# A change to a kernel

A Trainium2 kernel in raw Bass. Each change is traced through the code before it is run; then its result is given, and at the end why.

## The kernel

This version passes the check below. Parts that the changes do not touch are left out, as marked.

~~~python
from contextlib import ExitStack
import concourse.bass as bass
from concourse import mybir
F32 = mybir.dt.float32
I32 = mybir.dt.int32
U32 = mybir.dt.uint32
ALU = mybir.AluOpType
ACT = mybir.ActivationFunctionType
AX_X = mybir.AxisListType.X
P = 128
TILES = 8
SLOTS = 4
LAG = 2
WIN = 128
CHUNK = 256
PAD_DST = 8192
EPS = 1e-5
def gnn_kernel(nc, x, src, dst, w1, b1, gamma, beta, w2, b2, wl, bl, out):
    N, D = x.shape
    E = src.shape[0]
    HID = w1.shape[1]
    DH, HT = D // P, HID // P
    GE = TILES * P
    NG = -(-E // GE)
    TAIL = E - (NG - 1) * GE
    NWIN = -(-N // WIN)
    NCOL = max(N, NWIN * WIN) + WIN
    NB = -(-N // P)
    NCH = N // CHUNK
    REM = N - NCH * CHUNK
    BPC = CHUNK // P
    NP = NG // (2 * SLOTS)
    REST = 2 * (NP - LAG)
    assert NG % (2 * SLOTS) == 0 and NG <= P and NCH % 2 == 0 and 0 < REM <= P and D == 2 * P and HT % 2 == 0
    assert NCH - REST == 2
    assert N < PAD_DST - WIN
    x1_d = nc.dram_tensor("x1_d", (N, D), F32).ap()
    tables = [nc.dram_tensor(f"table{i}_d", (N, D), F32).ap() for i in range(2)]
    h_d = nc.dram_tensor("h_d", ((NCH + 1) * P, HT * CHUNK), F32).ap()
    with ExitStack() as ctx:
        def sb(name, shape, dt=F32):
            return ctx.enter_context(nc.sbuf_tensor(name, shape, dt))
        def sem(name):
            return ctx.enter_context(nc.semaphore(name))
        banks = [ctx.enter_context(nc.psum_tensor(f"bank{i}", [P, 512], F32)) for i in range(8)]
        iota = sb("iota", [P, P])
        iota1 = sb("iota1", [P, P])
        iotap = sb("iotap", [P, 1])
        ident = sb("ident", [P, P])
        before = sb("before", [NG, NG])
        ones = sb("ones", [P, 1])
# ... lines 52 to 58 stand in the diff
        bias_bc = sb("bias_bc", [P, 4, D])
        idx = sb("idx", [P, NG, TILES], I32)
        rel = sb("rel", [P, NG + 1, TILES])
        dst1 = sb("dst1", [P, NG, TILES])
        ctl = sb("ctl", [1, NG, 4], I32)
        early = sb("early", [1, 1], I32)
        least = sb("least", [1, NG])
        late = sb("late", [1, 3, NG])
        acc = sb("acc", [P, DH, NCOL])
        degrow = sb("degrow", [1, NCOL])
        ring = sb("ring", [P, SLOTS, TILES, D])
# ... lines 70 to 75 stand in the diff
        degroot = sb("degroot", [P, NB])
        dinv = sb("dinv", [P, NB])
        stats = sb("stats", [P, HT, NCH + 1, 6])
        bnmv = sb("bnmv", [P, HT, 2])
        bntmp = sb("bntmp", [P, 3, HT])
        bnscale = sb("bnscale", [P, HT])
        bnbias = sb("bnbias", [P, HT])
        xs = sb("xs", [P, 2, BPC, D])
        x1s = sb("x1s", [P, 2, BPC, D])
        ts = sb("ts", [P, 2, BPC, D])
        hs = sb("hs", [P, 2, HT, CHUNK])
        us = sb("us", [P, 2, DH, CHUNK])
        yt = sb("yt", [P, BPC, D])
        lnst = sb("lnst", [P, BPC, 6])
# ... lines 90 to 105 stand in the diff
        s_ptr = sem("s_ptr")
        s_idx = sem("s_idx")
        s_wtp = sem("s_wtp")
        s_wtc = sem("s_wtc")
        s_xl = [sem(f"s_xl{i}") for i in range(2)]
        s_xt = sem("s_xt")
        s_own = sem("s_own")
        s_h = sem("s_h")
        s_stats = sem("s_stats")
        s_hs = sem("s_hs")
        s_hst = [sem(f"s_hst{i}") for i in range(2)]
        s_hl = [sem(f"s_hl{i}") for i in range(2)]
        s_degl = sem("s_degl")
        s_degt = sem("s_degt")
        s_deg = sem("s_deg")
        s_rt = sem("s_rt")
        s_apart = sem("s_apart")
        aggs = [{
            "idxbuf": sem(f"s_idxbuf{a}"),
            "rows": [sem(f"s_rows{a}_{q}") for q in range(SLOTS)],
            "hot": sem(f"s_hot{a}"),
            "sum": sem(f"s_sum{a}"),
            "acc": sem(f"s_acc{a}"),
            "hotx": sem(f"s_hotx{a}"), "sumx": sem(f"s_sumx{a}"), "accx": sem(f"s_accx{a}"),
        } for a in range(4)]
        dense = [{
            "chunk": sem(f"s_chunk{a}"),
            "relu": sem(f"s_relu{a}"),
            "y": sem(f"s_y{a}"),
            "v": sem(f"s_v{a}"),
            "std": sem(f"s_std{a}"),
            "xl": [sem(f"s_dxl{a}_{i}") for i in range(2)],
            "st": [sem(f"s_st{a}_{i}") for i in range(2)],
            "tt": sem(f"s_tt{a}"),
            "self": sem(f"s_self{a}"),
# ... lines 141 to 146 stand in the diff
        def wait(eng, s, n):
            if not isinstance(n, int) or n > 0:
                eng.wait_ge(s, n)
        def wait_apart(eng, s, n):
            wait(eng, s, n)
            if not isinstance(n, int):
                eng.sem_inc(s_apart)
        def order(eng, s):
            n = [0]
            def step(ins):
                n[0] += 1
                ins.then_inc(s, 1)
                eng.wait_ge(s, n[0])
            return step
# ... lines 161 to 174 stand in the diff
                for u in range(2):
                    retire(u, u, 0, both * (LAG + 1) - behind)
            with eng.Fori(LAG + 1, NP) as i:
                for u in range(2):
                    some(i, range(u * SLOTS, (u + 1) * SLOTS))
                    with if_early(eng, True):
                        retire(i * 2 + (u - 2 * LAG), u, i - LAG, i * both + ((u + 1) * SLOTS - behind))
            with if_early(eng, False):
                for u in range(2):
                    retire(u, u, 0, NG)
                with eng.Fori(1, REST // 2) as i:
                    for u in range(2):
                        retire(i * 2 + u, u, i, NG)
            rest()
        LAST = [(NCH - 2, 0, CHUNK, NCH // 2 - 1), (NCH - 1, 1, CHUNK, NCH // 2 - 1), (NCH, 0, REM, NCH // 2)]
        def chunks(eng, body):
            for u in range(2):
                body(u, u, CHUNK, 0)
            with eng.Fori(1, NCH // 2) as i:
# ... lines 194 to 199 stand in the diff
            return [(b, min(P, n - b * P)) for b in range(-(-n // P))]
        def rows_of(t, c, n):
            v = t[bass.ds(c * CHUNK, n), :]
            return v.rearrange("(b p) d -> p b d", p=P) if n == CHUNK else v
        def tile_of(buf, u, n):
            return buf[:, u, :, :] if n == CHUNK else buf[0:n, u, 0, :]
        def halves(bank, n):
            return bank[:, :].rearrange("p (h n) -> p h n", h=DH)[:, :, 0:n]
        def hidden_at(c):
            return h_d[bass.ds(c * P, P), :]
        def stored(eng, a, per):
            eng.wait_ge(dense[a]["st"][0], 16 * per * (NCH // 2 + 1))
            eng.wait_ge(dense[a]["st"][1], 16 * per * (NCH // 2))
# ... lines 213 to 225 stand in the diff
                sp.dma_start(bias_bc[:, i, :], v.rearrange("(a n) -> a n", a=1).to_broadcast([P, D])).then_inc(s_wts, 16)
            def store_hidden(c, u):
                sp.wait_ge(s_hs, c * HP + HP)
                sp.dma_start(hidden_at(c), hs[:, u, :, :].rearrange("p m n -> p (m n)")).then_inc(s_hst[u], 16)
# ... lines 230 to 239 stand in the diff
            sp.dma_start(deg[0:NB - 1, :], degrow[0:1, 0:full]).then_inc(s_degl, 16)
# ... lines 241 to 260 stand in the diff
            dense_io(3, x1_d, ((x1s, out),))
            stored(sp, 3, 1)
        @block.gpsimd
        def _(pool):
            first = TAIL // P * P
            pool.memset(src_i[:, first:GE], 0)
            pool.memset(dst_i[:, first:GE], PAD_DST).then_inc(s_const, 1)
            pool.memset(degrow[:, :], 0.0)
            pool.memset(deg[:, :], 0.0)
            for t, base, step, cm in ((iota, 0, 1, 0), (iota1, 1, 1, 0), (iotap, 0, 0, 1)):
                pool.iota(t[:, :], pattern=[[step, t.shape[1]]], base=base, channel_multiplier=cm,
                          allow_small_or_imprecise_dtypes=True)
            pool.iota(least[:, :], pattern=[[CHUNK, NG // SLOTS], [0, SLOTS]], base=(1 - 2 * LAG) * CHUNK,
                      channel_multiplier=0, allow_small_or_imprecise_dtypes=True)
            pool.memset(rel[:, NG, :], float(PAD_DST))
            pool.memset(ones[:, :], 1.0)
            pool.memset(eps[:, :], EPS).then_inc(s_const, 1)
            def gather(a, table):
                g = aggs[a]
                with pool.Fori(0, NG // SLOTS) as i:
                    for q in range(SLOTS):
                        k = i * SLOTS + q
                        pool.wait_ge(g["sum"], SUM0 + k + 1 - SLOTS)
                        wait_apart(pool, g["idxbuf"], k + 1)
                        for j in range(TILES):
                            at = bass.IndirectOffsetOnAxis(ap=idxbuf[:, q, j:j + 1].bitcast(U32), axis=0)
# ... lines 287 to 298 stand in the diff
            gather(2, tables[1])
            stored(pool, 2, 1)
# ... lines 301 to 314 stand in the diff
                wait(act, s_hst[u], i * 16)
                for pr in range(HP):
                    act.wait_ge(s_stats, c * HP + pr + 1)
                    act.copy(hs[:, u, 2 * pr:2 * pr + 2, 0:n],
                             banks[pr % 2][:, :].rearrange("p (e n) -> p e n", e=2)[:, :, 0:n]).then_inc(s_hs, 1)
            def take(a, c, u, n, need):
                d = dense[a]
                wait(act, d["y"], c - 1)
                wait_apart(act, aggs[a]["acc"], ACC0 + need)
                act.copy(us[:, u, :, 0:n], acc[:, :, cols(c, n)]).then_inc(d["chunk"], 1)
            def finish(a, c, u, n, i):
# ... lines 326 to 335 stand in the diff
                    act.copy(idxbuf[:, q, :], idx[:, k, :]).then_inc(g["idxbuf"], 1)
                def retire(c, u, i, need):
                    if a > 0:
                        take(a, c, u, CHUNK, need)
                    if not isinstance(c, int) or c > 0:
                        finish(a, c - 1, 1 - u, CHUNK, i if u else i - 1)
                def rest():
                    if a > 0:
                        take(a, *LAST[0][0:3], NG)
                    finish(a, REST - 1, 1, CHUNK, REST // 2 - 1)
                    if a > 0:
                        take(a, *LAST[1][0:3], NG)
                    finish(a, *LAST[0])
                    if a > 0:
# ... lines 350 to 390 stand in the diff
                    if j % 4 == 3:
                        ins.then_inc(s_ptr, 1)
            pe.matmul(banks[6][0:1, 0:NG], gcol[:, 0:1], ident[0:NG, 0:NG], start=True, stop=True)
            pe.matmul(banks[6][0:1, P:P + NG], gcol[:, 3:4], ident[0:NG, 0:NG], start=True, stop=True)
            pe.matmul(banks[6][0:1, 2 * P:2 * P + NG], gcol[:, 3:4], before[:, :], start=True, stop=True).then_inc(s_ptr, 1)
            pe.wait_ge(s_idx, 8)
            pe.wait_ge(s_wts, 16 * 12)
            for l in range(3):
# ... lines 399 to 413 stand in the diff
                                        start=(j == 0), stop=(j == TILES - 1))
                ins.then_inc(signal, 1)
            def transpose(buf, bank, u, n):
                for b, rows in blocks(n):
                    for h in range(DH):
                        at = h * CHUNK + b * P
                        ins = pe.transpose(bank[:, at:at + rows], buf[0:rows, u, b, h * P:(h + 1) * P],
                                           ident[0:rows, 0:rows])
                return ins
            def hidden(c, u, n, i):
                pe.wait_ge(s_xl[u], i * 16 + 16)
                transpose(xs, banks[2 + u], u, n).then_inc(s_xt, 1)
                pe.wait_ge(s_own, c + 1)
                for pr in range(HP):
                    wait(pe, s_hs, c * HP + pr - 1)
                    for e in range(2):
                        m = 2 * pr + e
                        for h in range(DH):
                            ins = pe.matmul(banks[pr % 2][:, e * CHUNK:e * CHUNK + n], w1_s[:, h, m * P:(m + 1) * P],
                                            acc[:, h, cols(c, n)], start=(h == 0), stop=(h == DH - 1))
                    ins.then_inc(s_h, 1)
            def transpose_rows(a, c, u, n):
                d = dense[a]
                pe.wait_ge(d["v"], c * STEPS[a] + STEPS[a])
                wait(pe, d["self"], c - 1 if a > 0 else c)
                transpose(ts, banks[u], u, n).then_inc(d["tt"], 1)
            def layer(a, c, u, n):
                d = dense[a]
                pe.wait_ge(d["chunk"], c + 1)
                wait(pe, d["v"], (c - 2) * STEPS[a] + 1)
                for b, rows in blocks(n):
                    for h in range(DH):
                        ins = pe.matmul(banks[2 + u][0:rows, b * D:(b + 1) * D], us[:, u, h, b * P:b * P + rows],
                                        wt_s[:, a - 1, h, :], start=(h == 0), stop=(h == DH - 1))
                ins.then_inc(d["y"], 1)
            def aggregate(a):
                g = aggs[a]
# ... lines 451 to 465 stand in the diff
                    else:
                        layer(a, c, u, CHUNK)
                        if a < 3:
                            transpose_rows(a, c, u, CHUNK)
                def rest():
                    if a == 0:
                        for chunk in LAST:
                            hidden(*chunk)
                        return
                    layer(a, *LAST[0][0:3])
                    layer(a, *LAST[1][0:3])
                    if a < 3:
                        transpose_rows(a, *LAST[0][0:3])
                    layer(a, *LAST[2][0:3])
                    if a < 3:
                        transpose_rows(a, *LAST[1][0:3])
                        transpose_rows(a, *LAST[2][0:3])
                passes(pe, group, retire, rest)
# ... lines 484 to 514 stand in the diff
            step(dve.tensor_reduce(gcol[:, 1:2], mask_f, AX_X, ALU.max))
            dve.tensor_scalar(rel_f, dst_f, gcol[:, 0:1], None, ALU.subtract)
# ... lines 517 to 527 stand in the diff
            dve.tensor_tensor(late[:, 0, :], least[:, :], banks[6][0:1, 0:NG], ALU.is_gt)
            dve.drain()
            dve.tensor_tensor(late[:, 1, :], late[:, 0, :], banks[6][0:1, P:P + NG], ALU.add)
            dve.drain()
            dve.tensor_reduce(late[:, 2, 0:1], late[:, 1, :], AX_X, ALU.max)
# ... lines 533 to 541 stand in the diff
                    dve.tensor_tensor(to, to, bank[0:1, DH * WIN:DH * WIN + WIN], ALU.add)
                to = acc[:, :, bass.ds(start, WIN)]
                return dve.tensor_tensor(to, to, bank[:, 0:DH * WIN].rearrange("p (h n) -> p h n", h=DH), ALU.add)
            def hidden(c, u, n, i, done):
                dve.wait_ge(s_xt, c + 1)
                dve.wait_ge(aggs[0]["acc"], ACC0 + done)
                to = acc[:, :, cols(c, n)]
                dve.tensor_tensor(to, to, halves(banks[2 + u], n), ALU.add).then_inc(s_own, 1)
                for pr in range(HP):
                    dve.wait_ge(s_h, c * HP + pr + 1)
                    for e in range(2):
                        ins = dve.bn_stats(stats[:, 2 * pr + e, c, :], banks[pr % 2][:, e * CHUNK:e * CHUNK + n])
                    ins.then_inc(s_stats, 1)
            def aggregate(a):
                g = aggs[a]
# ... lines 557 to 563 stand in the diff
                    hot_of(k + 1, (q + 1) % 2)
                    wait_apart(dve, g["acc"], ACC0 + k)
                    with dve.If(wide > 0):
                        done = dve.value_load(ctl[0:1, k, 2:3], min_val=0, max_val=NWIN * NG)
                        dve.scalar_tensor_tensor(out=relx[:, 0, :], in0=rel[:, k, :], scalar=float(WIN),
                                                 in1=dst1[:, k, :], op0=ALU.is_ge, op1=ALU.mult)
                        dve.drain()
                        dve.tensor_scalar(relx[:, 1, :], relx[:, 0, :], float(WIN), None, ALU.add)
                        dve.drain()
# ... lines 573 to 579 stand in the diff
                    dve.wait_ge(g["sum"], SUM0 + k + 1)
                    add(a, start, banks[5 + q % 2]).then_inc(g["acc"], 1)
                def retire(c, u, i, done):
# ... lines 583 to 598 stand in the diff
                r = slice(0, rows)
                bank = banks[2 + u][r, 0:nb * D].rearrange("p (b d) -> p b d", d=D)
                y = yt[r, 0:nb, :]
                at = [0]
# ... lines 603 to 612 stand in the diff
                    step(*[dve.scalar_tensor_tensor(out=yt[r, b, :], in0=bank[:, b, :], scalar=scale(b),
# ... lines 614 to 620 stand in the diff
                dve.wait_ge(d["xl"][u], i * 16 + 16)
# ... lines 622 to 638 stand in the diff
            step(dve.tensor_scalar(degsum[:, :], banks[4][:, 0:NB], 1.0, None, ALU.add))
            dve.wait_ge(s_rt, 1)
            step(dve.reciprocal(dinv[:, :], degroot[:, :]))
            dve.wait_ge(s_stats, HP * (NCH + 1))
            for m in range(HT):
                ins = dve.bn_aggr(bnmv[:, m, :], stats[:, m, :, :].rearrange("p c s -> p (c s)"))
            step(ins)
            dve.wait_ge(s_wtc, 4)
            dve.wait_ge(s_rt, 2)
            b1_c, gamma_c, beta_c = (bncol[:, i * HT:(i + 1) * HT] for i in range(3))
            step(dve.reciprocal(bntmp[:, 1, :], bntmp[:, 0, :]))
            step(dve.tensor_tensor(bnscale[:, :], bntmp[:, 1, :], gamma_c, ALU.mult))
            step(dve.tensor_tensor(bntmp[:, 0, :], bnmv[:, :, 0], b1_c, ALU.add))
# ... lines 652 to 658 stand in the diff
_INS = ['x', 'src', 'dst', 'L0_gnn_W1', 'L0_gnn_b1', 'L0_gnn_gamma', 'L0_gnn_beta', 'L0_gnn_W2', 'L0_gnn_b2',
        'L1_gnn_W1', 'L1_gnn_b1', 'L1_gnn_W2', 'L1_gnn_b2', 'L1_gnn_W3', 'L1_gnn_b3']
def kernel(**inputs):
    import numpy as _np
    import concourse.bacc as _bacc
    from concourse import mybir as _mybir
    from concourse.bass_utils import run_bass_kernel_spmd as _run
    nc = _bacc.Bacc("TRN2", target_bir_lowering=False, num_devices=1)
# ... lines 667 to 672 left out
    gnn_kernel(nc, t["x"], t["src"], t["dst"], t["L0_gnn_W1"], t["L0_gnn_b1"], t["L0_gnn_gamma"], t["L0_gnn_beta"],
# ... lines 674 to 677 left out
~~~

## The check

Each version is built for the chip and then run in the instruction-level simulator with its race detector on. The run must end, and the outputs must be finite and agree with the reference within bounds. A version can fail by a data race, a semaphore race, a deadlock, NaN or inf, wrong values, a read of memory that it has not written, or a refusal by the build. The simulator fills memory that was never written with NaN and refuses most reads of bytes that still belong to an earlier tile. The race detector takes semaphore waits and drains, with what follows from them, as order. Queue order serves between TensorE's matmuls and transposes, except in the row-tile case below; on another engine it does not order a compute instruction's write after an earlier compute instruction's read, whatever the distance. It also counts as data races, when nothing orders them, two engines on one PSUM bank and 32-partition quadrant, reads included; two matmuls from different row tiles of one tiling mode into one bank and quadrant; and two Pool instructions in which different Q7 cores both read or both write the same 16 partitions, the cores being counted from each operand's start partition. A wait on an engine's compute instruction covers its earlier compute instructions. Most reads of SBUF or PSUM bytes last written under another tensor's name are refused, padding included.

## Change 1, to the kernel above

~~~diff
--- before.py
+++ after.py
@@ -52,7 +52,6 @@
         eps = sb("eps", [P, 1])
         w1_s = sb("w1_s", [P, DH, HID])
         w2_s = sb("w2_s", [P, HT, D])
-        wraw = sb("wraw", [P, 3, DH, D])
         wt_s = sb("wt_s", [P, 3, DH, D])
         bnrow = sb("bnrow", [3 * HT, P])
         bncol = sb("bncol", [P, 3 * HT])
@@ -70,6 +69,7 @@
         idxbuf = sb("idxbuf", [P, SLOTS, TILES], I32)
         hot = sb("hot", [P, 2, TILES, WIN])
         hotx = sb("hotx", [P, TILES, WIN])
+        hotsum = sb("hotsum", [P, 3, WIN])
         relx = sb("relx", [P, 2, TILES])
         deg = sb("deg", [NB, P])
         degsum = sb("degsum", [P, NB])
@@ -90,16 +90,17 @@
         lnmv = sb("lnmv", [P, BPC, 2])
         lnstd = sb("lnstd", [P, BPC])
         lnrec = sb("lnrec", [P, BPC])
-        flat = ring[:, :, :, :].rearrange("p s t d -> p (s t d)")
-        def stage(i):
-            return flat[0:NG, i * GE:(i + 1) * GE]
-        dst_i, src_i = stage(0).bitcast(I32), stage(1).bitcast(I32)
-        dst_f, src_f, rel_f, dst1_f = stage(2), stage(3), stage(4), stage(5)
-        mask_f = stage(6)
+        spare = hs[0:NG, :, :, :].rearrange("p b m n -> p (b m n)")
+        dst_i, src_i = spare[:, 0:GE].bitcast(I32), spare[:, GE:2 * GE].bitcast(I32)
+        dst_f, src_f = spare[:, 2 * GE:3 * GE], spare[:, 3 * GE:4 * GE]
+        rel_f, dst1_f = (t[0:NG, :, :, :].rearrange("p s b d -> p (s b d)") for t in (x1s, ts))
+        mask_f = us[0:NG, :, :, :].rearrange("p s h n -> p (s h n)")
         gcol = sb("gcol", [NG, 6])
-        hT = flat[:, 0:2 * HT * CHUNK].rearrange("p (b m n) -> p b m n", b=2, m=HT)
+        wraw = [hotx[:, i * 4:i * 4 + 4, :].rearrange("p t w -> p (t w)").rearrange("p (h d) -> p h d", h=DH)
+                for i in range(2)] + [yt[:, :, :]]
+        hT = ring[:, :, :, :].rearrange("p s t d -> p (s t d)")[:, 0:2 * HT * CHUNK].rearrange("p (b m n) -> p b m n", b=2, m=HT)
         s_const = sem("s_const")
-        s_edge = sem("s_edge")
+        s_edge = [sem(f"s_edge{i}") for i in range(2)]
         s_wts = sem("s_wts")
         s_setup = sem("s_setup")
         s_edgef = sem("s_edgef")
@@ -141,6 +142,7 @@
         } for a in range(4)]
         STEPS = [7, 2, 2, 6]
         ADDED, NORMED = 2, 4
+        HOTS = [2, 1, 1, 1]
         HP = HT // 2
         SUM0, ACC0 = SLOTS, 2
         block = ctx.enter_context(nc.Block())
@@ -161,14 +163,17 @@
         def if_early(eng, want):
             flag = eng.value_load(early[0:1, 0:1], min_val=0, max_val=1)
             return eng.If(flag > 0) if want else eng.If(flag < 1)
-        def passes(eng, group, retire, rest, ahead=False):
+        def passes(eng, group, retire, rest, ahead=False, between=None):
             both = 2 * SLOTS
             behind = SLOTS if ahead else 0
             def some(i, gs):
                 for g in gs:
                     group(i * both + g, g % SLOTS, i * 2 + g // SLOTS)
             if ahead:
-                some(0, range(both))
+                some(0, range(SLOTS))
+                if between is not None:
+                    between()
+                some(0, range(SLOTS, both))
             with eng.Fori(1 if ahead else 0, LAG + 1) as i:
                 some(i, range(both))
             with if_early(eng, True):
@@ -194,6 +199,19 @@
                 for u in range(2):
                     body(i * 2 + u, u, CHUNK, i)
             body(NCH, 0, REM, NCH // 2)
+        def kept_first(eng, body):
+            body(0, NCH, 0, REM, 0)
+            body(1, NCH - 1, 1, CHUNK, 0)
+            for u in range(2):
+                body(2 + u, u, u, CHUNK, 1)
+            with eng.Fori(2, NCH // 2) as i:
+                for u in range(2):
+                    body(i * 2 + u, i * 2 + (u - 2), u, CHUNK, i)
+            body(NCH, NCH - 2, 0, CHUNK, NCH // 2)
+        def step_chunk(s):
+            if isinstance(s, int) and s < 2:
+                return (NCH, REM) if s == 0 else (NCH - 1, CHUNK)
+            return s - 2, CHUNK
         def cols(c, n):
             return bass.ds(c * CHUNK, n)
         def blocks(n):
@@ -213,13 +231,13 @@
         @block.sync
         def _(sp):
             sp.wait_ge(s_const, 1)
-            for t, e in ((dst_i, dst), (src_i, src)):
-                sp.dma_start(t[0:NG - 1, :], e[0:(NG - 1) * GE].rearrange("(g e) -> g e", e=GE)).then_inc(s_edge, 16)
-                sp.dma_start(t[NG - 1:NG, 0:TAIL], e[(NG - 1) * GE:E].rearrange("(a e) -> a e", a=1)).then_inc(s_edge, 16)
+            for t, e in ((src_i, src), (dst_i, dst)):
+                sp.dma_start(t[0:NG - 1, :], e[0:(NG - 1) * GE].rearrange("(g e) -> g e", e=GE)).then_inc(s_edge[t is dst_i], 16)
+                sp.dma_start(t[NG - 1:NG, 0:TAIL], e[(NG - 1) * GE:E].rearrange("(a e) -> a e", a=1)).then_inc(s_edge[t is dst_i], 16)
             sp.dma_start(w1_s[:, :, :], w1.rearrange("(h p) n -> p h n", p=P)).then_inc(s_wts, 16)
             sp.dma_start(w2_s[:, :, :], w2.rearrange("(m p) n -> p m n", p=P)).then_inc(s_wts, 16)
             for l in range(3):
-                sp.dma_start(wraw[:, l, :, :], wl[l].rearrange("(h p) n -> p h n", p=P)).then_inc(s_wts, 16)
+                sp.dma_start(wraw[l], wl[l].rearrange("(h p) n -> p h n", p=P)).then_inc(s_wts, 16)
             for i, v in enumerate((b1, gamma, beta)):
                 sp.dma_start(bnrow[i * HT:(i + 1) * HT, :], v.rearrange("(m p) -> m p", p=P)).then_inc(s_wts, 16)
             for i, v in enumerate((b2, *bl)):
@@ -230,10 +248,9 @@
             def hidden_io(c, u, n, i):
                 wait(sp, s_xt, c - 1)
                 sp.dma_start(tile_of(xs, u, n), rows_of(x, c, n)).then_inc(s_xl[u], 16)
-                if not isinstance(c, int) or c > 0:
+                if not isinstance(c, int) or 0 < c < NCH:
                     store_hidden(c - 1, 1 - u)
             chunks(sp, hidden_io)
-            store_hidden(NCH, 0)
             sp.wait_ge(aggs[0]["acc"], ACC0 + NG)
             sp.wait_ge(s_const, 2)
             full = (NB - 1) * P
@@ -241,20 +258,23 @@
             sp.dma_start(deg[NB - 1:NB, 0:N - full], degrow[0:1, full:N]).then_inc(s_degl, 16)
             def dense_io(a, source, stores):
                 d, K = dense[a], STEPS[a]
-                def load(c, u, n, i):
+                def body(s, c, u, n, i):
                     if source is not None:
-                        wait(sp, d["v"], (c - 2) * K + ADDED)
+                        wait(sp, d["v"], (s - 2) * K + ADDED)
                         sp.dma_start(tile_of(xs, u, n), rows_of(source, c, n)).then_inc(d["xl"][u], 16)
-                def store(c, u, n):
-                    sp.wait_ge(d["v"], c * K + K)
+                    if not isinstance(s, int) or s > 0:
+                        store(s - 1, 1 - u)
+                def store(s, u):
+                    c, n = step_chunk(s) if a == 0 else (s, REM if isinstance(s, int) and s == NCH else CHUNK)
+                    sp.wait_ge(d["v"], s * K + K)
                     for buf, t in stores:
                         sp.dma_start(rows_of(t, c, n), tile_of(buf, u, n)).then_inc(d["st"][u], 16)
-                def body(c, u, n, i):
-                    load(c, u, n, i)
-                    if not isinstance(c, int) or c > 0:
-                        store(c - 1, 1 - u, CHUNK)
-                chunks(sp, body)
-                store(NCH, 0, REM)
+                if a == 0:
+                    kept_first(sp, body)
+                else:
+                    chunks(sp, lambda c, u, n, i: body(c, c, u, n, i))
+                store(NCH, 0)
+            sp.wait_ge(s_xt, NCH + 1)
             dense_io(0, x, ((x1s, x1_d), (ts, tables[0])))
             dense_io(1, None, ((ts, tables[1]),))
             dense_io(2, None, ((ts, tables[0]),))
@@ -287,12 +307,13 @@
                             pool.indirect_dma_start(out=ring[:, q, j, :], out_offset=None, in_=table[:, :],
                                                     in_offset=at).then_inc(g["rows"][q], 16)
             gather(0, x)
-            pool.wait_ge(s_hst[0], 16 * (NCH // 2 + 1))
-            pool.wait_ge(s_hst[1], 16 * (NCH // 2))
-            def load_hidden(c, u, n, i):
-                wait(pool, dense[0]["relu"], c - 1)
-                pool.dma_start(hs[:, u, :, :].rearrange("p m n -> p (m n)"), hidden_at(c)).then_inc(s_hl[u], 16)
-            chunks(pool, load_hidden)
+            pool.wait_ge(s_hst[0], 16 * (NCH // 2))
+            pool.wait_ge(s_hst[1], 16 * (NCH // 2 - 1))
+            def load_hidden(s, c, u, n, i):
+                if not isinstance(s, int) or s > 1:
+                    pool.wait_ge(dense[0]["relu"], s - 1)
+                    pool.dma_start(hs[:, u, :, :].rearrange("p m n -> p (m n)"), hidden_at(c)).then_inc(s_hl[u], 16)
+            kept_first(pool, load_hidden)
             stored(pool, 0, 2)
             gather(1, tables[0])
             stored(pool, 1, 1)
@@ -301,14 +322,14 @@
             gather(3, tables[0])
         @block.scalar
         def _(act):
-            def own_term(a, c, u, n):
+            def own_term(a, s, c, u, n):
                 d = dense[a]
-                wait_apart(act, d["tt"], c + 1)
+                wait_apart(act, d["tt"], s + 1)
                 act.copy(acc[:, :, cols(c, n)], halves(banks[u], n)).then_inc(d["self"], 1)
-            def roots(a, c, n):
+            def roots(a, s, n):
                 d = dense[a]
                 rows, nb = min(n, P), len(blocks(n))
-                act.wait_ge(d["v"], c * STEPS[a] + NORMED)
+                act.wait_ge(d["v"], s * STEPS[a] + NORMED)
                 act.activation(lnstd[0:rows, 0:nb], lnmv[0:rows, 0:nb, 1], ACT.Sqrt,
                                bias=eps[0:rows, :]).then_inc(d["std"], 1)
             def keep_hidden(c, u, n, i):
@@ -326,10 +347,10 @@
                 if a == 0:
                     keep_hidden(c, u, n, i)
                 elif a < 3:
-                    own_term(a, c, u, n)
+                    own_term(a, c, c, u, n)
                 else:
                     roots(a, c, n)
-            def aggregate(a):
+            def aggregate(a, between=None):
                 g = aggs[a]
                 def group(k, q, i):
                     wait(act, g["rows"][q], i * (16 * TILES))
@@ -350,41 +371,44 @@
                         take(a, *LAST[2][0:3], NG)
                     finish(a, *LAST[1])
                     finish(a, *LAST[2])
-                passes(act, group, retire, rest, ahead=True)
-            act.wait_ge(s_idx, 8)
-            for l in range(3):
-                act.wait_ge(s_wtp, l + 1)
-                act.copy(wt_s[:, l, :, :], halves(banks[2 + l], D)).then_inc(s_wtc, 1)
-            act.wait_ge(s_wtp, 4)
-            act.copy(bncol[:, :], banks[7][:, 0:3 * HT]).then_inc(s_wtc, 1)
-            aggregate(0)
+                passes(act, group, retire, rest, ahead=True, between=between)
+            def weights():
+                for l in range(3):
+                    act.wait_ge(s_wtp, l + 1)
+                    act.copy(wt_s[:, l, :, :], halves(banks[2 + l], D)).then_inc(s_wtc, 1)
+                act.wait_ge(s_wtp, 4)
+                act.copy(bncol[:, :], banks[7][:, 0:3 * HT]).then_inc(s_wtc, 1)
+                act.wait_ge(s_idx, 8)
+            act.wait_ge(s_idx, 2)
+            aggregate(0, weights)
             act.wait_ge(s_deg, 1)
             act.activation(degroot[:, :], degsum[:, :], ACT.Sqrt).then_inc(s_rt, 1)
             act.wait_ge(s_deg, 3)
             act.activation(bntmp[:, 0, :], bnmv[:, :, 1], ACT.Sqrt, bias=eps[:, :]).then_inc(s_rt, 1)
             act.wait_ge(s_deg, 9)
-            def mlp(c, u, n, i):
+            def mlp(s, c, u, n, i):
                 d = dense[0]
-                act.wait_ge(s_hl[u], i * 16 + 16)
-                wait(act, d["y"], c - 1)
+                wait(act, s_hl[u], i * 16)
+                wait(act, d["y"], s - 1)
                 for m in range(HT):
                     ins = act.activation(hT[:, u, m, 0:n], hs[:, u, m, 0:n], ACT.Relu,
                                          scale=bnscale[:, m:m + 1], bias=bnbias[:, m:m + 1])
                 ins.then_inc(d["relu"], 1)
-                if not isinstance(c, int) or c > 1:
-                    own_term(0, c - 2, u, CHUNK)
-                if not isinstance(c, int) or c > 0:
-                    roots(0, c - 1, CHUNK)
-            chunks(act, mlp)
-            own_term(0, NCH - 1, 1, CHUNK)
-            roots(0, NCH, REM)
-            own_term(0, NCH, 0, REM)
+                if not isinstance(s, int) or s > 1:
+                    c2, n2 = step_chunk(s - 2)
+                    own_term(0, s - 2, c2, u, n2)
+                if not isinstance(s, int) or s > 0:
+                    roots(0, s - 1, step_chunk(s - 1)[1])
+            kept_first(act, mlp)
+            own_term(0, NCH - 1, NCH - 3, 1, CHUNK)
+            roots(0, NCH, CHUNK)
+            own_term(0, NCH, NCH - 2, 0, CHUNK)
             for a in range(1, 4):
                 aggregate(a)
         @block.tensor
         def _(pe):
-            pe.wait_ge(s_edgef, 1)
             for i, t in enumerate((src_f, rel_f, dst1_f)):
+                pe.wait_ge(s_edgef, 1 + (i > 0))
                 for j in range(TILES):
                     ins = pe.transpose(banks[2 * i + j // 4][:, (j % 4) * P:(j % 4) * P + NG],
                                        t[:, j * P:(j + 1) * P], ident[0:NG, 0:NG])
@@ -399,15 +423,13 @@
                 for ih in range(DH):
                     for oh in range(DH):
                         at = ih * D + oh * P
-                        ins = pe.transpose(banks[2 + l][:, at:at + P], wraw[:, l, oh, ih * P:(ih + 1) * P], ident[:, :])
+                        ins = pe.transpose(banks[2 + l][:, at:at + P], wraw[l][:, oh, ih * P:(ih + 1) * P], ident[:, :])
                 ins.then_inc(s_wtp, 1)
             pe.transpose(banks[7][:, 0:3 * HT], bnrow[:, :], ident[0:3 * HT, 0:3 * HT]).then_inc(s_wtp, 1)
             pe.wait_ge(s_wtc, 4)
-            def sums(a, bank, rows, hots, signal):
+            def sums(a, bank, rows, hots, total, signal):
                 if a == 0:
-                    for j in range(TILES):
-                        pe.matmul(bank[0:1, DH * WIN:DH * WIN + WIN], ones[:, :], hots[:, j, :],
-                                  start=(j == 0), stop=(j == TILES - 1))
+                    pe.matmul(bank[0:1, DH * WIN:DH * WIN + WIN], ones[:, :], total, start=True, stop=True)
                 for h in range(DH):
                     for j in range(TILES):
                         ins = pe.matmul(bank[:, h * WIN:(h + 1) * WIN], rows[:, j, h * P:(h + 1) * P], hots[:, j, :],
@@ -451,15 +473,16 @@
                 pe.sem_inc(g["sum"], SUM0)
                 def group(k, q, i):
                     wide = pe.value_load(ctl[0:1, k, 1:2], min_val=0, max_val=1)
-                    pe.wait_ge(g["hot"], k + 1)
+                    pe.wait_ge(g["hot"], (k + 1) * HOTS[a])
                     pe.wait_ge(g["rows"][q], i * (16 * TILES) + 16 * TILES)
                     with pe.If(wide > 0):
                         done = pe.value_load(ctl[0:1, k, 2:3], min_val=0, max_val=NWIN * NG)
                         with pe.Fori(0, NWIN) as w:
-                            pe.wait_ge(g["hotx"], done + w + 1)
-                            sums(a, banks[7], ring[:, q, :, :], hotx, g["sumx"])
+                            pe.wait_ge(g["hotx"], (done + w) * HOTS[a] + HOTS[a])
+                            sums(a, banks[7], ring[:, q, :, :], hotx, hotsum[:, 2, :], g["sumx"])
                     pe.wait_ge(g["acc"], ACC0 + k - 1)
-                    sums(a, banks[5 + q % 2], ring[:, q, :, :], hot[:, q % 2, :, :], g["sum"])
+                    sums(a, banks[5 + q % 2], ring[:, q, :, :], hot[:, q % 2, :, :],
+                         hotsum[:, q % 2, :], g["sum"])
                 def retire(c, u, i, done):
                     if a == 0:
                         hidden(c, u, CHUNK, i)
@@ -484,31 +507,37 @@
             aggregate(0)
             pe.wait_ge(s_degl, 32)
             pe.transpose(banks[4][:, 0:NB], deg[:, :], ident[0:NB, 0:NB]).then_inc(s_degt, 1)
-            def mlp(c, u, n, i):
+            def mlp(s, c, u, n, i):
                 d = dense[0]
-                pe.wait_ge(d["relu"], c + 1)
-                wait(pe, d["v"], (c - 2) * STEPS[0] + 1)
+                pe.wait_ge(d["relu"], s + 1)
+                wait(pe, d["v"], (s - 2) * STEPS[0] + 1)
                 for b, rows in blocks(n):
                     for m in range(HT):
                         ins = pe.matmul(banks[2 + u][0:rows, b * D:(b + 1) * D], hT[:, u, m, b * P:b * P + rows],
                                         w2_s[:, m, :], start=(m == 0), stop=(m == HT - 1))
-                    if b == 0:
-                        if not isinstance(c, int) or c > 0:
-                            transpose_rows(0, c - 1, 1 - u, CHUNK)
+                    if b == 0 and (not isinstance(s, int) or s > 0):
+                        transpose_rows(0, s - 1, 1 - u, step_chunk(s - 1)[1])
                 ins.then_inc(d["y"], 1)
-            chunks(pe, mlp)
-            transpose_rows(0, NCH, 0, REM)
+            kept_first(pe, mlp)
+            transpose_rows(0, NCH, 0, CHUNK)
             for a in range(1, 4):
                 aggregate(a)
         @block.vector
         def _(dve):
             step = order(dve, s_setup)
             dve.wait_ge(s_const, 2)
+            dve.tensor_scalar(ident[:, :], iota[:, :], iotap[:, :], None, ALU.is_equal)
             dve.tensor_scalar(before[:, :], iota[0:NG, 0:NG], iotap[0:NG, :], float(NWIN), ALU.is_gt, ALU.mult)
-            dve.tensor_scalar(ident[:, :], iota[:, :], iotap[:, :], None, ALU.is_equal)
-            dve.wait_ge(s_edge, 64)
-            dve.tensor_copy(src_f, src_i)
+            dve.wait_ge(s_edge[0], 32)
+            dve.tensor_copy(src_f, src_i).then_inc(s_edgef, 1)
+            dve.wait_ge(s_edge[1], 32)
             step(dve.tensor_copy(dst_f, dst_i))
+            def by_edge(n, t):
+                for e in range(2):
+                    dve.wait_ge(s_ptr, 2 * n + e + 1)
+                    dve.tensor_copy(t[:, 0:NG, 4 * e:4 * e + 4].rearrange("p g t -> p t g"),
+                                    banks[2 * n + e][:, :].rearrange("p (t g) -> p t g", g=P)[:, :, 0:NG]).then_inc(s_idx, 1)
+            by_edge(0, idx)
             dve.tensor_reduce(gcol[:, 0:1], dst_f, AX_X, ALU.min)
             step(dve.scalar_tensor_tensor(out=mask_f, in0=dst_f, scalar=float(PAD_DST), in1=dst_f, op0=ALU.is_lt,
                                           op1=ALU.mult))
@@ -517,11 +546,8 @@
             dve.tensor_scalar(dst1_f, dst_f, 1.0, None, ALU.add)
             step(dve.tensor_tensor(gcol[:, 2:3], gcol[:, 1:2], gcol[:, 0:1], ALU.subtract))
             dve.tensor_scalar(gcol[:, 3:4], gcol[:, 2:3], float(WIN), None, ALU.is_ge).then_inc(s_edgef, 1)
-            for n, t in enumerate((idx, rel, dst1)):
-                for e in range(2):
-                    dve.wait_ge(s_ptr, 2 * n + e + 1)
-                    dve.tensor_copy(t[:, 0:NG, 4 * e:4 * e + 4].rearrange("p g t -> p t g"),
-                                    banks[2 * n + e][:, :].rearrange("p (t g) -> p t g", g=P)[:, :, 0:NG]).then_inc(s_idx, 1)
+            by_edge(1, rel)
+            by_edge(2, dst1)
             dve.wait_ge(s_ptr, 7)
             dve.tensor_copy(ctl[:, :, 0:3].rearrange("p g c -> p c g"),
                             banks[6][0:1, 0:3 * P].rearrange("p (c g) -> p c g", g=P)[:, :, 0:NG]).then_inc(s_idx, 1)
@@ -533,9 +559,12 @@
             dve.drain()
             dve.tensor_scalar(early[:, :], late[:, 2, 0:1], 0.5, None, ALU.is_lt).then_inc(s_idx, 1)
             dve.memset(acc[:, :, :], 0.0).then_inc(s_setup, 1)
-            def one_hot(out, at, numbers):
-                return dve.tensor_tensor(out, at.unsqueeze(2).to_broadcast([P, TILES, WIN]),
-                                         numbers[:, :].unsqueeze(1).to_broadcast([P, TILES, WIN]), ALU.is_equal)
+            def one_hot(a, out, at, numbers, total, signal, n):
+                dve.tensor_tensor(out, at.unsqueeze(2).to_broadcast([P, TILES, WIN]),
+                                  numbers[:, :].unsqueeze(1).to_broadcast([P, TILES, WIN]), ALU.is_equal).then_inc(signal, 1)
+                if a == 0:
+                    dve.wait_ge(signal, n * HOTS[0] + 1)
+                    dve.tensor_reduce(total, out.rearrange("p t w -> p w t"), AX_X, ALU.add).then_inc(signal, 1)
             def add(a, start, bank):
                 if a == 0:
                     to = degrow[0:1, bass.ds(start, WIN)]
@@ -557,7 +586,7 @@
                 dve.sem_inc(g["acc"], ACC0)
                 def hot_of(k, slot):
                     dve.wait_ge(g["sum"], SUM0 + k - 1)
-                    one_hot(hot[:, slot, :, :], rel[:, k, :], iota).then_inc(g["hot"], 1)
+                    one_hot(a, hot[:, slot, :, :], rel[:, k, :], iota, hotsum[:, slot, :], g["hot"], k)
                 def group(k, q, i):
                     start = dve.value_load(ctl[0:1, k, 0:1], min_val=0, max_val=N - 1)
                     wide = dve.value_load(ctl[0:1, k, 1:2], min_val=0, max_val=1)
@@ -573,7 +602,7 @@
                         with dve.Fori(0, NWIN) as w:
                             dve.tensor_scalar(relx[:, 1, :], relx[:, 1, :], -float(WIN), None, ALU.add)
                             dve.drain()
-                            one_hot(hotx[:, :, :], relx[:, 1, :], iota1).then_inc(g["hotx"], 1)
+                            one_hot(a, hotx[:, :, :], relx[:, 1, :], iota1, hotsum[:, 2, :], g["hotx"], done + w)
                             dve.wait_ge(g["sumx"], done + w + 1)
                             add(a, w * WIN, banks[7]).then_inc(g["accx"], 1)
                             dve.wait_ge(g["accx"], done + w + 1)
@@ -583,16 +612,16 @@
                     if a == 0:
                         hidden(c, u, CHUNK, i, done)
                     else:
-                        rows_done(a, c, u, CHUNK, i)
+                        rows_done(a, c, c, u, CHUNK, i)
                 def rest():
                     for chunk in LAST:
                         if a == 0:
                             hidden(*chunk, NG)
                         else:
-                            rows_done(a, *chunk)
+                            rows_done(a, chunk[0], *chunk)
                 hot_of(0, 0)
                 passes(dve, group, retire, rest)
-            def rows_done(a, c, u, n, i):
+            def rows_done(a, s, c, u, n, i):
                 d, K = dense[a], STEPS[a]
                 rows, bs = min(n, P), blocks(n)
                 nb = len(bs)
@@ -603,10 +632,10 @@
                 def step(*ins, apart=False):
                     at[0] += 1
                     ins[-1].then_inc(d["v"], 1)
-                    (wait_apart if apart or at[0] == K else wait)(dve, d["v"], c * K + at[0])
+                    (wait_apart if apart or at[0] == K else wait)(dve, d["v"], s * K + at[0])
                 def scale(b):
                     return dinv[r, bass.ds(c * BPC + b, 1)]
-                dve.wait_ge(d["y"], c + 1)
+                dve.wait_ge(d["y"], s + 1)
                 if a == 0:
                     step(dve.tensor_tensor(y, bank, bias_bc[r, 0:1, :].to_broadcast([rows, nb, D]), ALU.add))
                 else:
@@ -614,7 +643,7 @@
                                                     in1=bias_bc[r, a, :], op0=ALU.mult, op1=ALU.add) for b in range(nb)])
                 if a in (1, 2):
                     wait(dve, d["st"][u], i * 16)
-                    wait(dve, d["tt"], c - 1)
+                    wait(dve, d["tt"], s - 1)
                     step(*[dve.tensor_scalar(ts[r, u, b, :], yt[r, b, :], 0.0, scale(b), ALU.max, ALU.mult)
                            for b in range(nb)])
                     return
@@ -622,17 +651,18 @@
                 step(dve.scalar_tensor_tensor(out=y, in0=y, scalar=0.0, in1=xs[r, u, 0:nb, :], op0=ALU.max, op1=ALU.add))
                 step(*[dve.bn_stats(lnst[r, b, :], yt[r, b, :]) for b in range(nb)], apart=True)
                 step(*[dve.bn_aggr(lnmv[r, b, :], lnst[r, b, :]) for b in range(nb)])
-                dve.wait_ge(d["std"], c + 1)
+                dve.wait_ge(d["std"], s + 1)
                 step(dve.reciprocal(lnrec[r, 0:nb], lnstd[r, 0:nb]))
                 wait(dve, d["st"][u], i * (32 if a == 0 else 16))
                 step(*[dve.tensor_scalar(x1s[r, u, b, :], yt[r, b, :], lnmv[r, b, 0:1], lnrec[r, b:b + 1],
                                          ALU.subtract, ALU.mult) for b in range(nb)])
                 if a == 0:
-                    wait(dve, d["tt"], c - 1)
+                    wait(dve, d["tt"], s - 1)
                     step(*[dve.tensor_scalar(ts[r, u, b, :], x1s[r, u, b, :], scale(b), None, ALU.mult)
                            for b in range(nb)])
             dve.wait_ge(s_setup, 5)
             dve.wait_ge(s_idx, 8)
+            dve.wait_ge(s_wtp, 3)
             aggregate(0)
             step = order(dve, s_deg)
             dve.wait_ge(s_degt, 1)
@@ -652,7 +682,7 @@
             step(dve.tensor_tensor(bntmp[:, 2, :], b1_c, bntmp[:, 0, :], ALU.subtract))
             step(dve.tensor_tensor(bntmp[:, 1, :], bntmp[:, 2, :], bnscale[:, :], ALU.mult))
             step(dve.tensor_tensor(bnbias[:, :], bntmp[:, 1, :], beta_c, ALU.add))
-            chunks(dve, lambda c, u, n, i: rows_done(0, c, u, n, i))
+            kept_first(dve, lambda s, c, u, n, i: rows_done(0, s, c, u, n, i))
             for a in range(1, 4):
                 dve.wait_ge(dense[a - 1]["self"], NCH + 1)
                 aggregate(a)
~~~

### Trace

1. Inventory.
 - Buffers: `wraw` removed as a tensor (6 KiB per partition); `hotsum` added (1.5 KiB). Staging leaves `ring` for `hs`, `x1s`, `ts`, `us`; `wraw` becomes views of `hotx` and `yt`.
 - `s_edge` splits in two; `HOTS`; `passes(..., between)`; `kept_first`, `step_chunk`.
 - SP: src edges loaded first, last two hidden chunks not stored, step-indexed `dense_io`.
 - Pool: lower `s_hst` totals; steps 0 and 1 not loaded.
 - ACT: `own_term`/`roots` take a step, `weights` runs between slot groups, idx copies start at `s_idx` 2.
 - PE: `s_edgef` 1 then 2, one degree matmul on `hotsum`, step-based `mlp`.
 - DVE: `by_edge`, a reduce in `one_hot`, step-based `rows_done`, a wait on `s_wtp` 3.

2. Sizes of the views. `x1s` and `ts` hold 2·2·256 = 1024 floats and `us` holds 2·2·256 = 1024; each equals GE = 1024. `wraw[0]` is `hotx[:, 0:4, :]`, 4·128 = 512 = DH·D; `yt` is [P,2,256], the same. `spare` needs 4·1024 = 4096 floats and `hs` has 2·HT·256, so HT must be at least 8. HID is not printed; `hT` inside `ring` (8192 floats) permits HT up to 16. HT = 8 gives exactly 4096. SBUF use falls overall.

3. Edge setup. Pool memsets the `src_i` and `dst_i` tails, then `s_const` 1; SP waits for it. Each list gets two DMAs, 32 per semaphore: `s_edge[t is dst_i]` indexes 0 for src and 1 for dst. DVE waits 32 on each, the full totals. DVE writes `ident`, then `src_f` with `s_edgef` 1. PE waits 1 before the src transposes, which also covers `ident`. They give `s_ptr` 1 and 2, which `by_edge(0, idx)` needs, so no cycle. `rel_f`, `dst1_f`, `before` and `gcol` precede `s_edgef` 2; PE waits 1+1 = 2. The `step` counts remain dst_f 1, mask_f 2, reduce 3, subtract 4, acc memset 5, matching `s_setup` 5. `s_idx` stays 2+2+2+1+1 = 8.

4. Can staging bytes be overwritten while still read? `hs` is first rewritten by ACT's `keep_hidden`, after `weights` has waited `s_idx` 8; DVE reached that past its `s_ptr` waits, so PE's reads of `src_f` and DVE's own reads are finished. `x1s` and `ts` are rewritten by DVE after `s_ptr` 7. `us` is rewritten by ACT in `take`, far later. `hotx` and `yt` are rewritten by DVE only after `s_wtp` 3, the third weight transpose. Each view stays in its tensor's name, so the bytes are also read under the name that wrote them.

5. Does the early start deadlock? ACT waits `s_idx` 2 and copies idx for k = 0..3 with no rows wait (i = 0). Then `weights` waits `s_wtp`; PE reaches it after `s_idx` 8 and `s_wts` 192, neither of which needs ACT. PE then waits `s_wtc` 4, enters `aggregate(0)` and adds SUM0 = 4. Pool needs sum ≥ k+1, met for k = 0..3, and gathers. ACT's groups 4..7 wait rows 128, which those gathers give. No cycle; `early` is read only after `weights` has waited `s_idx` 8.

6. One-hot counts for a = 0. For k = 0: compare raises `hot` to 1, DVE waits 0·2+1, reduce raises it to 2; PE waits (0+1)·2 = 2. For k = 5: 11, then 12; PE waits 12. For k = NG the extra one only reaches 2NG+2. Is `hotsum` overwritten under PE? `hot_of(k+1)` waits sum ≥ SUM0+k, so groups 0..k−1, including k−1 on the same slot, have finished. The wide path waits (done+w)·2+1 on DVE and (done+w)·2+2 on PE, and `sumx` paces reuse of slot 2. For a > 0, HOTS is 1 and the old counts hold. Every increment comes from DVE in order.

7. The degree matmul: `ones` [P,1] against `hotsum` [P,128], `start=True, stop=True`, to columns 256..383 of the bank. The next start clears bits but leaves data, as the Trainium skill's PSUM page states, so the degree sums survive. The sum over tiles then partitions equals the old eight-matmul sum.

8. Kept hidden chunks. NCH is even: chunk NCH sits in `hs` slot 0 and NCH−1 in slot 1. SP stores chunk c−1 for 0 < c < NCH, thus 0..NCH−2: NCH/2 in slot 0 and NCH/2−1 in slot 1, exactly Pool's waits. `keep_hidden(NCH)` waits 16·NCH/2 on `s_hst[0]`, which includes chunk NCH−2.

9. With `store_hidden(NCH, 0)` gone, its wait on the final `s_hs` is gone too. Does ACT read its own last copies unordered in step 0? Queue order alone would not serve. ACT's `degroot` activation follows those copies and raises `s_rt` to 1; DVE waits that before the `dinv` reciprocal, which precedes `s_deg` 3; ACT waits 3, then 9. A wait on that activation covers the earlier copies, so the loop closes. The lost ordering on `xs` is replaced by `sp.wait_ge(s_xt, NCH + 1)`.

10. Step order. `kept_first` gives s = 0 → NCH (REM), 1 → NCH−1, 2 → 0, 3 → 1, loop s = 4 → 2, last s = NCH → NCH−2. Every chunk once, slot = s mod 2.
 - Pool at s = 2 waits relu 1, so slot 0 was consumed; ACT waits `s_hl[0]` 16 at i = 1; at s = NCH, 16·NCH/2, and the loads number NCH/2.
 - `xl`: step s = 2, i = 1 needs 32, the second load in slot 0. `st` needs i·32 = 32, the two stores of step 0. The final total 2·16·(NCH/2+1) matches `stored(pool, 0, 2)`.

11. Lagged uses. ACT in step 2 calls `own_term(0, 0, NCH, 0, REM)`; step 3 uses NCH−1; step 4 uses chunk 0. The tail covers steps NCH−1 (chunk NCH−3) and NCH (chunk NCH−2). `roots` at s = 1 uses REM rows, matching `rows_done`. SP's loop at s = 4 stores step 3 as chunk 1; the last store is chunk NCH−2. PE's `transpose_rows(s−1)` needs v = 7s and self ≥ s−1; `own_term(s−2)` follows relu s on ACT and needs only tt s−1. It advances.

12. Later layers: `rows_done(a, c, c, ...)` and `rows_done(a, chunk[0], *chunk)` keep s = c; `store` takes REM only at the integer NCH. `roots(a, c, n)` still fits its signature.

13. Forecast: a pass. The riskiest access is ACT's read of chunk NCH in `hs`, closed by `act.wait_ge(s_deg, 3)` through `s_rt` 1. What remains open is HT and the builder's view handling.

Verdict before the run: it passes the check (chance of passing: 86 in 100).

### Result

The version passed the check.

## Why change 1 passed

A near version failed with a data race:

~~~text
RaceCondition: Single-core race (core 0)
WRITE(xs) without proper synchronization with prior op WRITE(xs) that updates s_xl0 to 208, but this WRITE only waited on s_xl0 >= 192. Both are SDMA packets (numbered per (queue, engine) ring, over the whole run, in the order their producers registered them): prior is packets on HWDGE queue of SP (qSPDynamicHW) engines 0,1 (#63 on engine 0); current is packets on HWDGE queue of SP (qSPDynamicHW) engines 0,1 (#66 on engine 0): same ring (engine 0), but no packet from #63 up to (not including) #66 carries DMB or WB, and a bit on the later packet itself orders nothing before it. Remedy: DMB or W [cut]
[cut]
~~~

From that version to this one:

~~~diff
--- before.py
+++ after.py
@@ -143,4 +143,5 @@
         STEPS = [7, 2, 2, 6]
         ADDED, NORMED = 2, 4
+        HOTS = [2, 1, 1, 1]
         HP = HT // 2
         SUM0, ACC0 = SLOTS, 2
@@ -274,4 +275,5 @@
                     chunks(sp, lambda c, u, n, i: body(c, c, u, n, i))
                 store(NCH, 0)
+            sp.wait_ge(s_xt, NCH + 1)
             dense_io(0, x, ((x1s, x1_d), (ts, tables[0])))
             dense_io(1, None, ((ts, tables[1]),))
@@ -472,10 +474,10 @@
                 def group(k, q, i):
                     wide = pe.value_load(ctl[0:1, k, 1:2], min_val=0, max_val=1)
-                    pe.wait_ge(g["hot"], (k + 1) * (2 if a == 0 else 1))
+                    pe.wait_ge(g["hot"], (k + 1) * HOTS[a])
                     pe.wait_ge(g["rows"][q], i * (16 * TILES) + 16 * TILES)
                     with pe.If(wide > 0):
                         done = pe.value_load(ctl[0:1, k, 2:3], min_val=0, max_val=NWIN * NG)
                         with pe.Fori(0, NWIN) as w:
-                            pe.wait_ge(g["hotx"], (done + w) * (2 if a == 0 else 1) + (2 if a == 0 else 1))
+                            pe.wait_ge(g["hotx"], (done + w) * HOTS[a] + HOTS[a])
                             sums(a, banks[7], ring[:, q, :, :], hotx, hotsum[:, 2, :], g["sumx"])
                     pe.wait_ge(g["acc"], ACC0 + k - 1)
@@ -562,5 +564,5 @@
                                   numbers[:, :].unsqueeze(1).to_broadcast([P, TILES, WIN]), ALU.is_equal).then_inc(signal, 1)
                 if a == 0:
-                    dve.wait_ge(signal, n * 2 + 1)
+                    dve.wait_ge(signal, n * HOTS[0] + 1)
                     dve.tensor_reduce(total, out.rearrange("p t w -> p w t"), AX_X, ALU.add).then_inc(signal, 1)
             def add(a, start, bank):
~~~

The easiest place to break was `xs` slot 0, where the hidden pass hands over to `dense_io(0, ...)`. The last hidden load, of chunk NCH, brings `s_xl[0]` to 16·(NCH/2+1). That is the message's 208, so NCH is 24. The old `store_hidden(NCH, 0)` waited on `s_hs`, which implied that PE had transposed that chunk; the change removes it.

The SP waits left before the new load do not reach it. `wait(sp, s_xt, c - 1)` asks for 23 transposes at c = 24, so chunk 22, whose own `s_xl[0]` wait was 192. `aggs[0]["acc"]` at `ACC0 + NG` covers groups, while the last three hidden chunks run in `rest()`. Step 0 of `dense_io` waits for nothing on `d["v"]`, since (0 − 2)·K + ADDED is negative.

The line that holds is `sp.wait_ge(s_xt, NCH + 1)`. PE increments `s_xt` for chunk 24 only after `s_xl[0]` 208, so both the write and PE's read have ended. The near version lacks it, and its message reports exactly that: the prior write updates `s_xl0` to 208, the later one waited on 192. The deciding rule is in the message and the Trainium skill's DMA page: on one ring, a DMA's write is not ordered after an earlier DMA's write without a completion wait.

On a chip. No chip run of this version is shown, and a pass in the simulator leaves that open.

The trace in hindsight. The forecast was right. Step 9 decided it, with "The lost ordering on `xs` is replaced by `sp.wait_ge(s_xt, NCH + 1)`". That names the right line, but runs no numbers: neither the 208 against 192 nor why `acc` at `ACC0 + NG` is too early. Step 13 then ranked ACT's read of chunk NCH in `hs` as the riskiest access, while the near run failed on `xs`. The closure through `s_rt` and `s_deg` does hold in the code.

The pass settles both doubts left open in step 13, HT's size and the view handling.

To carry over. When a change removes a last store together with its wait, check what the next DMA into a reused load buffer still waits on. Count whether it covers the final earlier load into that slot, since one queue does not order two DMA writes.
